# A change to a kernel

A Trainium2 kernel in raw Bass. Each change is traced through the code before it is run; then its result is given, and at the end why.

## The kernel

This version passes the check below. Parts that the changes do not touch are left out, as marked.

~~~python
from contextlib import ExitStack
import numpy as np
import concourse.bass as bass
from concourse import mybir
F32 = mybir.dt.float32
BF16 = mybir.dt.bfloat16
ALU = mybir.AluOpType
ACT = mybir.ActivationFunctionType
AX = mybir.AxisListType
P = 128
TPB = 2
ROWS = 257
HEADS_A, DIM_A, FEAT = 16, 8, 64
GH = 8
HEADS, DH, WIN = 8, 64, 64
UH = 4
EPS_LN, EPS_A = 1e-5, 1e-6
MASKED = -2.0 ** 100
# ... lines 19 to 32 left out
def window_masks():
# ... lines 34 to 36 left out
    before = np.where(i > j, MASKED, 0.0)
    odd = np.concatenate([before, own], 1)
    even = np.concatenate([own, before], 1)
    first = np.concatenate([own, np.full((WIN, WIN), MASKED)], 1)
    both = [np.concatenate([first, odd], 0), np.concatenate([even, odd], 0)]
# ... lines 42 to 49 left out
def build(nc, x, w_qkv, w_out, b_out, rf, wqkv, q_scale, k_scale, wo, ln_g, ln_b, w1, b1, w2, b2, out,
          upto=5):
    B, N, D = x.shape
    assert N == TPB * P and D == P
    L, _, QKV = wqkv.shape
    INNER = QKV // 3
# ... lines 56 to 65 left out
    with ExitStack() as ctx:
        def sb(name, shape, dt=F32):
            return ctx.enter_context(nc.sbuf_tensor(name, shape, dt))
        def sem(name):
            return ctx.enter_context(nc.semaphore(name))
        x1_d = nc.dram_tensor("x1_d", [B, N, D], F32, kind="Internal").ap()
        y_d = [nc.dram_tensor(f"y{n}_d", [B, ROWS, D], F32, kind="Internal").ap() for n in range(2 * L)]
        ident = sb("ident", [P, P])
# ... lines 74 to 87 left out
        wo_s = sb("wo_s", [P, L, INNER // P, D])
# ... lines 89 to 97 left out
        bank = [pairs[n // 2][:, 512 * (n % 2):512 * (n % 2) + 512] for n in range(8)]
# ... lines 99 to 107 left out
        def load(eng, dst, src):
            eng.dma_start(dst, src).then_inc(w_in, 16)
            n_w[0] += 16
        block = ctx.enter_context(nc.Block())
        def setup_sync(sp):
# ... lines 113 to 141 left out
            for n in range(2 * L):
                sp.dma_start(y_d[n][:, 0, :], zrow[:, :]).then_inc(zero_out, 16)
        def setup_gpsimd(pool):
            nc.gpsimd.memset(ident[:], 0.0).then_inc(set_c, 1)
# ... lines 146 to 149 left out
        def setup_vector(dve):
# ... lines 151 to 153 left out
            nc.vector.tensor_copy(ident_b[:], ident[:]).then_inc(set_done, 1)
# ... lines 155 to 167 left out
            nc.vector.memset(vt[:], 1.0).then_inc(set_done, 1)
            nc.vector.memset(ve[:], 1.0).then_inc(set_done, 1)
        N_SET = 1 + 4 * L + 4 + 4
        def setup_tensor(pe):
            pe.wait_ge(set_c, 2)
            pe.wait_ge(w_in, n_w[0])
            for c in range(4):
                nc.tensor.transpose(bank[c][:, 0:P], wq_raw[:, c, :], ident[:]).then_inc(set_ps, 1)
        def setup_done(eng):
            eng.wait_ge(set_done, N_SET)
            eng.wait_ge(set_c, 3)
            eng.wait_ge(w_in, n_w[0])
# ... lines 180 to 212 left out
        FT = 2 * TPB
        f_h = sb("f_h", [P, 2, FT, D])
        f_y = sb("f_y", [P, 2, FT, D])
        f_x1 = sb("f_x1", [P, 2, FT, D])
# ... lines 217 to 233 left out
        yt = sb("yt", [P, 2, TPB, D])
        hT = sb("hT", [P, N])
# ... lines 236 to 245 left out
        qrot = sb("qrot", [P, TPB, INNER])
        krot = sb("krot", [P, TPB, INNER])
        qT = sb("qT", [P, TPB, 4, P])
        kT = sb("kT", [P, 4, TPB, P])
        vt = sb("vt", [P, 2, TPB, HEADS, DH + 1])
        ve = sb("ve", [P, 2, HEADS, DH + 1])
        mx = sb("mx", [P, 2, UH])
        nb = sb("nb", [P, 2, UH])
        pr = sb("pr", [P, 2, UH, P])
        pT = sb("pT", [P, 2, UH, P])
# ... lines 256 to 266 stand in the diff
        def until(eng, s, v):
            if isinstance(v, int) and v <= 0:
                return
            eng.wait_ge(s, v)
        def apart(eng):
            eng.sem_inc(passed, 1)
        def inv_std(pool, ve, rs, mv, stats_ready, v, ve_sem, rs_sem):
            until(pool, stats_ready, v)
            apart(pool)
            nc.gpsimd.tensor_scalar(ve, mv, EPS_LN, None, ALU.add).then_inc(ve_sem, 1)
            pool.wait_ge(ve_sem, v)
            nc.gpsimd.tensor_tensor(rs, ve, half_neg[:, 0:ve.shape[-1]], ALU.pow).then_inc(rs_sem, 1)
        def stats(dve, src, st, mv, tiles, st_sem, v, mv_sem):
            for t in range(tiles):
                nc.vector.bn_stats(st[:, t, :], src[:, t, :]).then_inc(st_sem, 1)
# ... lines 282 to 299 left out
        def par_of(i, odd):
            return i % 2 if isinstance(i, int) else int(odd)
        def a_sync(sp, i, ahead, now, behind, odd=True):
# ... lines 303 to 318 left out
        def a_pool(pool, i, ahead, now, behind, odd=True):
# ... lines 320 to 322 left out
            if behind:
                n = i - 1
                inv_std(pool, a_ve2[:], a_rs2[:], a_mv2[:, :, 1], A["mv2"], n + 1, A["ve2"], A["rs2"])
                pool.wait_ge(A["yn"], n + 1)
                pool.wait_ge(A[f"xr_in{1 - p}"], 16 * half_count(n))
                until(pool, A[f"out{1 - p}"], 32 * (half_count(n) - 1))
                nc.gpsimd.tensor_tensor(a_x1[:, 1 - p], a_y2[:], xr[:, 1 - p], ALU.add).then_inc(A["x1"], 1)
                inv_std(pool, a_ve3[:], a_rs3[:], a_mv3[:, :, 1], A["mv3"], n + 1, A["ve3"], A["rs3"])
        def a_act(act, i, ahead, now, behind, odd=True):
# ... lines 332 to 339 left out
            if now:
                act.wait_ge(A["xT_ps"], i + 1)
                nc.scalar.copy(a_xT[:], bank[6][:, 0:N]).then_inc(A["xT"], 1)
# ... lines 343 to 363 left out
            if behind:
                act.wait_ge(A["oT_ps"], n + 1)
                nc.scalar.copy(a_oT[:], bank[6][:, 0:N]).then_inc(A["oT"], 1)
# ... lines 367 to 371 left out
        def a_pe(pe, i, ahead, now, behind, odd=True):
# ... lines 373 to 426 left out
            if behind:
# ... lines 428 to 433 left out
                m.then_inc(A["o_ps"], 1)
                pe.wait_ge(A["o"], n + 1)
                pe.wait_ge(A["v"], i + 1 if now else i)
                for t in range(TPB):
                    m = nc.tensor.transpose(bank[6][:, t * P:(t + 1) * P], a_o[:, t, :], ident[:])
                m.then_inc(A["oT_ps"], 1)
                pe.wait_ge(A["oT"], n + 1)
# ... lines 441 to 443 left out
                m.then_inc(A["w_ps"], 1)
# ... lines 445 to 450 left out
        def a_dve(dve, i, ahead, now, behind, odd=True):
            p = par_of(i, odd)
            n = i - 1
            if ahead:
                dve.wait_ge(A[f"x_in{1 - p}"], 16 * half_count(i + 1))
# ... lines 456 to 465 left out
            if ahead:
                dve.wait_ge(A["rs"], i + 2)
# ... lines 468 to 473 left out
                dve.sem_inc(A["xn"], 1)
            if behind:
                o = bank[7][:, 160:448].rearrange("p (h c) -> p h c", c=9)
                rd = a_rd[:].rearrange("p t h -> p (t h)")
                dve.wait_ge(A["o_ps"], n + 1)
                nc.vector.tensor_scalar(rd, o[:, :, 8], EPS_A, None, ALU.add).then_inc(A["rd"], 1)
# ... lines 480 to 486 left out
                dve.wait_ge(A["w_ps"], n + 1)
                nc.vector.tensor_tensor(a_y[:], bank[6][:, N:2 * N].rearrange("p (t d) -> p t d", d=D),
                                        bout[:].unsqueeze(1).broadcast_to([P, TPB, D]), ALU.add).then_inc(A["y"], 1)
# ... lines 490 to 495 left out
                j.then_inc(A["yn"], 1)
# ... lines 497 to 499 left out
                until(dve, A[f"out{1 - p}"], 32 * (half_count(n) - 1))
                for t in range(TPB):
                    j = normal(a_yo[:, 1 - p], a_x1[:, 1 - p], a_mv3, a_rs3, t)
                j.then_inc(A["yo"], 1)
# ... lines 504 to 510 stand in the diff
                until(sp, T["hT_ps"], 2 * (n - 1))
                for c, row in ((0, 1), (1, 0)):
                    sp.dma_start(hs[:, p, :, 64 * c:64 * c + 64],
                                 y_d[2 * l][bass.ds(i, 1), row:row + N, 64 * c:64 * c + 64].rearrange(
                                     "b (t p) d -> p (b t) d", p=P)).then_inc(T[f"h_in{p}"], 16)
            if behind:
                b = i - 1
                n = l * B + b
# ... lines 519 to 531 stand in the diff
                for t in range(TPB):
                    pool.wait_ge(T["ss"], 2 * n + t + 1)
                    apart(pool)
                    nc.gpsimd.tensor_scalar(ss[:, p, t, :], ss[:, p, t, :], 1e-24, None, ALU.max
                                            ).then_inc(T["ssm"], 1)
                    pool.wait_ge(T["ssm"], 2 * n + t + 1)
# ... lines 538 to 541 left out
                    rotary(nc.gpsimd, pool, qraw[:, t, :], m1q, m2q, qrot[:, t, :], l, 0, t, T["qm"],
                           2 * (2 * n + t + 1), T["qT_ps"], 2 * (n - 1) + t + 1 if not isinstance(n, int) or n else 0,
                           T["qrot"])
        def rotary(on, eng, src, m1, m2, dst, l, a, t, m_sem, m_count, read_sem, read_count, done):
# ... lines 546 to 551 left out
                sin = ltab[:, l, a + 1, t, 32 * c:32 * c + 32].unsqueeze(1).broadcast_to([P, HEADS, DH // 2])
                on.tensor_tensor(d4[:, :, c, :], s4[:, :, 1 - c, :], sin, ALU.mult).then_inc(m_sem, 1)
# ... lines 554 to 560 stand in the diff
            def exps(u):
                act.wait_ge(T["nb"], 4 * n + u + 1)
                until(act, T["pT_ps"], 4 * n + u - 1)
                for j in range(UH):
                    h = 2 * j + u % 2
                    e = nc.scalar.activation(pr[:, u % 2, j, :], bank[u % 2][:, j * P:(j + 1) * P], ACT.Exp,
                                             bias=nb[:, u % 2, j:j + 1], scale=rr[:, 1 - p, u // 2, h:h + 1])
                e.then_inc(T["p"], 1)
            def qk_in(t):
                act.wait_ge(T["q_ps"], 2 * n1 + t + 1)
                until(act, T["qrot"], 2 * (n1 - 1) + t + 1 if not isinstance(n1, int) or n1 else 0)
                nc.scalar.copy(qraw[:, t, :], bank[6 + t][:])
                until(act, T["ss"], 2 * n1 + t)
                nc.scalar.activation(sq[:, 0:INNER], bank[6 + t][:], ACT.Square).then_inc(T["q"], 1)
                act.wait_ge(T["k_ps"], 2 * n1 + t + 1)
                until(act, T["kn"], 2 * (n1 - 1) + t + 1 if not isinstance(n1, int) or n1 else 0)
                nc.scalar.copy(kraw[:, t, :], bank[7 - t][:])
                nc.scalar.activation(sq[:, INNER:], bank[7 - t][:], ACT.Square).then_inc(T["k"], 1)
            def v_in(t):
                act.wait_ge(T["v_ps"], 2 * n1 + t + 1)
                until(act, T["o_ps"], 4 * (n1 - 1))
                v = bank[6 + t][:].rearrange("p (h d) -> p h d", d=DH)
# ... lines 583 to 625 stand in the diff
            def peak(u):
                dve.wait_ge(T["s_ps"], 4 * n + u + 1)
# ... lines 628 to 632 left out
                                               in1=rr[:, 1 - p, u // 2, u % 2:HEADS:2], op0=ALU.mult, op1=ALU.mult
                                               ).then_inc(T["nb"], 1)
# ... lines 635 to 647 stand in the diff
            def squares(t):
                dve.wait_ge(T["k"], 2 * n1 + t + 1)
                nc.vector.tensor_reduce(ss[:, p, t, :], sq[:].rearrange("p (h d) -> p h d", d=DH), AX.X, ALU.add
                                        ).then_inc(T["ss"], 1)
            def keys(t):
                dve.wait_ge(T["rr"], 2 * n1 + t + 1)
                until(dve, T["krot"], 2 * n1 + t)
                nc.vector.tensor_tensor(kn[:].rearrange("p (h d) -> p h d", d=DH),
                                        kraw[:, t, :].rearrange("p (h d) -> p h d", d=DH),
                                        rr[:, p, t, HEADS:].unsqueeze(2).broadcast_to([P, HEADS, DH]), ALU.mult
                                        ).then_inc(T["kn"], 1)
# ... lines 659 to 701 stand in the diff
            def turn(src, t, b, into):
                for j in range(4):
                    m = nc.tensor.transpose(bank[b][:, j * P:(j + 1) * P], src[:, t, j * P:(j + 1) * P], ident[:])
                m.then_inc(into, 1)
            def project(t):
                pe.wait_ge(T["hT"], 2 * n1 + t + 1)
                if t == 0:
                    until(pe, T["k"], 2 * n1)
                else:
                    pe.wait_ge(T["k"], 2 * n1 + 1)
                nc.tensor.matmul(bank[6 + t][:], hT[:, t * P:(t + 1) * P], wqkv_s[:, l, 0:INNER],
                                 start=True, stop=True).then_inc(T["q_ps"], 1)
                until(pe, T["v"], 2 * n1 + t)
                nc.tensor.matmul(bank[7 - t][:], hT[:, t * P:(t + 1) * P], wqkv_s[:, l, INNER:2 * INNER],
                                 start=True, stop=True).then_inc(T["k_ps"], 1)
                pe.wait_ge(T["q"], 2 * n1 + t + 1)
                nc.tensor.matmul(bank[6 + t][:], hT[:, t * P:(t + 1) * P], wqkv_s[:, l, 2 * INNER:],
                                 start=True, stop=True).then_inc(T["v_ps"], 1)
            def scores(u):
                t, b = u // 2, bank[u % 2]
                pe.wait_ge(T["qT"], 2 * n + t + 1)
                pe.wait_ge(T["kT"], 2 * n + t + 1)
                until(pe, T["p"], 4 * n + u - 1)
                nc.tensor.matmul(b[:], ident_b[:], masks[:, t, :], start=True, stop=False, skip_group_check=True)
                for j in range(UH):
                    r, c = 64 * (u % 2), j
                    own = kT[r:r + 64, c, 1 - t, :]
                    for w in range(2):
                        q = qT[r:r + 64, t, c, 64 * w:64 * w + 64]
# ... lines 731 to 733 left out
                        elif t == 0:
                            nc.tensor.matmul(o[:, 0:64], q, own[:, 0:64], start=False, stop=True,
                                             skip_group_check=True)
                        else:
                            both = kT[r:r + 64, c, :, :].rearrange("p t (w k) -> p (t w) k", k=64)[:, 0:4:3, :]
                            nc.tensor.matmul(o, q, both, start=False, stop=True, skip_group_check=True)
# ... lines 740 to 843 stand in the diff
            m = l * M + i
            until(sp, G["xn"], 1 * (m - 1))
            until(sp, G["yb"], 1 * (m - 1))
            if l == L - 1:
                until(sp, G["o"], i - 1)
            for k in range(2):
                b = 2 * i + k
                tt = slice(TPB * k, TPB * k + TPB)
                for c, row in ((0, 1), (1, 0)):
                    sp.dma_start(f_h[:, p, tt, 64 * c:64 * c + 64],
                                 y_d[2 * l + 1][bass.ds(b, 1), row:row + N, 64 * c:64 * c + 64].rearrange(
                                     "b (t p) d -> p (b t) d", p=P)).then_inc(G[f"in{p}"], 16)
                sp.dma_start(f_y[:, p, tt, :], y_d[2 * l + 1][bass.ds(b, 1), 1:ROWS, :].rearrange(
                    "b (t p) d -> p (b t) d", p=P)).then_inc(G[f"in{p}"], 16)
                if l == L - 1:
                    sp.dma_start(f_x1[:, p, tt, :], x1_d[bass.ds(b, 1)].rearrange("b (t p) d -> p (b t) d", p=P)
                                 ).then_inc(G[f"in{p}"], 16)
        def f_in_count(l, i):
            return 96 * (M // 2 * l) + (96 if l < L - 1 else 128) * half_count(i)
        def f_store(sp, l, i, odd=False):
            p = par_of(i, odd)
            m = l * M + i
            src, ready = (f_o, "o") if l == L - 1 else (f_yn, "yn")
            until(sp, G[ready], i + 1 if l == L - 1 else m + 1)
            for k in range(2):
                tt = slice(TPB * k, TPB * k + TPB)
                if l == L - 1:
                    dst = out[bass.ds(2 * i + k, 1)]
                else:
                    dst = y_d[2 * l + 2][bass.ds(2 * i + k, 1), 1:ROWS, :]
                sp.dma_start(dst.rearrange("b (t p) d -> p (b t) d", p=P), src[:, p, tt, :]
                             ).then_inc(G[f"out{p}"], 16)
        def f_pool(pool, l, i, odd=False):
            p = par_of(i, odd)
            m = l * M + i
            inv_std(pool, f_ve[:], f_rs[:], f_mv[:, :, 1], G["mv"], m + 1, G["ve"], G["rs"])
            until(pool, G["yn"], m - 1)
            nc.gpsimd.tensor_tensor(f_yb[:, p], f_y[:, p], b2_s[:, l, :].unsqueeze(1).broadcast_to([P, FT, D]),
                                    ALU.add).then_inc(G["yb"], 1)
        def f_pool_end(pool, l, i, odd=False):
            if l == L - 1:
                p = par_of(i, odd)
                inv_std(pool, f_ve2[:], f_rs2[:], f_mv2[:, :, 1], G["mv2"], i + 1, G["ve2"], G["rs2"])
                pool.wait_ge(G["ln"], i + 1)
                until(pool, G[f"out{p}"], 32 * (M // 2 * l) + 32 * (half_count(i) - 1))
                nc.gpsimd.tensor_tensor(f_o[:, p], f_ln[:], f_x1[:, p], ALU.add).then_inc(G["o"], 1)
        def f_act(act, l, i, odd=False):
            m = l * M + i
            for c in range(HC):
                w = HW[c]
                act.wait_ge(G["g_ps"], HC * m + c + 1)
                until(act, G["u"], HC * m + c - 1)
                nc.scalar.activation(f_g[0:w, c % 2, :], bank[2 + c % 2][0:w, :], ACT.Gelu,
                                     bias=b1_s[0:w, l, 1, c:c + 1]).then_inc(G["g"], 1)
        def f_dve_in(dve, l, i, odd=False):
            p = par_of(i, odd)
            m = l * M + i
            dve.wait_ge(G[f"in{p}"], f_in_count(l, i))
            until(dve, G["rs"], m)
            stats(dve, f_h[:, p], f_st, f_mv, FT, G["st"], FT * (m + 1), G["mv"])
            dve.wait_ge(G["rs"], m + 1)
            until(dve, G["hT_ps"], m)
            for t in range(FT):
                j = normal(f_xn, f_h[:, p], f_mv, f_rs, t)
            j.then_inc(G["xn"], 1)
        def f_dve_turned(dve, l, i, odd=False):
            p = par_of(i, odd)
            m = l * M + i
            dve.wait_ge(G["hT_ps"], m + 1)
            until(dve, G["a_ps"], HC * (m - 1))
            nc.vector.tensor_scalar(f_hT[:, p, :], bank[0][:], lngb[:, l, 0:1], lngb[:, l, 1:2], ALU.mult, ALU.add
                                    ).then_inc(G["hT"], 1)
        def f_dve_gate(dve, l, i, odd=False):
            p = par_of(i, odd)
            m = l * M + i
            until(dve, G["w_ps"], m - 1)
            for c in range(HC):
                w = HW[c]
                dve.wait_ge(G["g"], HC * m + c + 1)
                dve.wait_ge(G["a_ps"], HC * m + c + 1)
                nc.vector.scalar_tensor_tensor(out=f_u[0:w, p, c, :], in0=bank[4 + c % 2][0:w, :],
                                               scalar=b1_s[0:w, l, 0, c:c + 1], in1=f_g[0:w, c % 2, :],
                                               op0=ALU.add, op1=ALU.mult).then_inc(G["u"], 1)
        def f_dve_out(dve, l, i, odd=False):
            p = par_of(i, odd)
            m = l * M + i
            dve.wait_ge(G["yb"], m + 1)
            dve.wait_ge(G["w_ps"], m + 1)
# ... lines 932 to 935 left out
            nc.vector.tensor_tensor(f_yn[:, p].rearrange("p t d -> p (t d)"), f_yb[:, p].rearrange("p t d -> p (t d)"),
                                    bank[6 + p][:], ALU.add).then_inc(G["yn"], 1)
            if l == L - 1:
                dve.wait_ge(G["yn"], m + 1)
# ... lines 940 to 946 left out
        def f_pe_turn(pe, l, i, odd=False):
            m = l * M + i
            pe.wait_ge(G["xn"], m + 1)
            until(pe, G["hT"], m)
            for t in range(FT):
                j = nc.tensor.transpose(bank[0][:, t * P:(t + 1) * P], f_xn[:, t, :], ident[:])
            j.then_inc(G["hT_ps"], 1)
        def f_pe_up(pe, l, i, odd=False):
            p = par_of(i, odd)
            m = l * M + i
            pe.wait_ge(G["hT"], m + 1)
            for c in range(HC):
                w = HW[c]
                k = HC * m + c
                until(pe, G["g"], k - 1 if c else k)
                nc.tensor.matmul(bank[2 + c % 2][0:w, :], w1_s[:, l, HID + c * P:HID + c * P + w], f_hT[:, p, :],
                                 start=True, stop=True).then_inc(G["g_ps"], 1)
                until(pe, G["u"], k - 1 if c else k)
                nc.tensor.matmul(bank[4 + c % 2][0:w, :], w1_s[:, l, c * P:c * P + w], f_hT[:, p, :],
                                 start=True, stop=True).then_inc(G["a_ps"], 1)
        def f_pe_down(pe, l, i, odd=False):
            p = par_of(i, odd)
            m = l * M + i
            pe.wait_ge(G["u"], HC * (m + 1))
            until(pe, G["yn"], m - 1)
            for t in range(FT):
                for c in range(HC):
# ... lines 974 to 987 stand in the diff
        def _(sp):
            setup_sync(sp)
            steps(sp, lambda *a, **k: a_sync(sp, *a, **k))
            for p in range(2):
                sp.wait_ge(A[f"out{p}"], 16 * B)
            sp.wait_ge(zero_out, 16 * 2 * L)
# ... lines 994 to 1012 stand in the diff
        @block.gpsimd
        def _(pool):
            setup_gpsimd(pool)
            setup_done(pool)
            steps(pool, lambda *a, **k: a_pool(pool, *a, **k))
            for l in range(L):
# ... lines 1019 to 1029 stand in the diff
            steps(act, lambda *a, **k: a_act(act, *a, **k))
            for l in range(L):
# ... lines 1032 to 1039 stand in the diff
            setup_done(dve)
            steps(dve, lambda *a, **k: a_dve(dve, *a, **k))
            for l in range(L):
# ... lines 1043 to 1057 stand in the diff
            setup_done(pe)
            steps(pe, lambda *a, **k: a_pe(pe, *a, **k))
            for l in range(L):
# ... lines 1061 to 1072 stand in the diff
def kernel(**inputs):
    import numpy as _np
    import concourse.bacc as _bacc
# ... lines 1076 to 1088 left out
~~~

## The check

Each version is built for the chip and then run in the instruction-level simulator with its race detector on. The run must end, and the outputs must be finite and agree with the reference within bounds. A version can fail by a data race, a semaphore race, a deadlock, NaN or inf, wrong values, a read of memory that it has not written, or a refusal by the build. The simulator fills memory that was never written with NaN and refuses most reads of bytes that still belong to an earlier tile.

## Change 1, to the kernel above

~~~diff
--- before.py
+++ after.py
@@ -256,11 +256,11 @@
         rl = sb("rl", [P, 2, UH])
         ot = sb("ot", [P, TPB, INNER])
         oT = sb("oT", [P, TPB, 4, P])
-        yn = sb("yn", [P, TPB, D])
+        yn = sb("yn", [P, 2, TPB, D])
         T = {k: sem("T_" + k) for k in (
             "h_in0", "h_in1", "y_in0", "y_in1", "hT_ps", "hT", "q_ps", "k_ps", "v_ps", "q", "k", "v", "ss", "rr",
             "kn", "km", "krot", "qm", "qrot", "qT_ps", "qT", "kT_ps", "kT", "s_ps", "mx", "nb", "p", "pT_ps", "pTa",
-            "pTb", "o_ps", "rl", "o", "oT_ps", "oT", "w_ps", "yn", "out", "ssm")}
+            "pTb", "o_ps", "rl", "o", "oT_ps", "oT", "w_ps", "yn", "out0", "out1", "ssm")}
         G = {k: sem("F_" + k) for k in (
             "in0", "in1", "st", "mv", "ve", "rs", "xn", "hT_ps", "hT", "g_ps", "a_ps", "g", "u", "yb", "w_ps", "yn",
             "st2", "mv2", "ve2", "rs2", "ln", "o", "out0", "out1")}
@@ -504,7 +504,7 @@
         def half_count(n):
             return n // 2 + 1
         MASK_FIRST = True
-        def t_sync(sp, l, i, now, behind, odd=True):
+        def t_sync(sp, l, i, now, behind, tail, odd=True):
             p = par_of(i, odd)
             if now:
                 n = l * B + i
@@ -519,13 +519,13 @@
                 until(sp, T["yn"], 2 * (n - 1))
                 sp.dma_start(yt[:, 1 - p], y_d[2 * l][bass.ds(b, 1), 1:ROWS, :].rearrange(
                     "b (t p) d -> p (b t) d", p=P)).then_inc(T[f"y_in{1 - p}"], 16)
-        def t_store(sp, l, i, odd=True):
-            b = i - 1
-            n = l * B + b
-            sp.wait_ge(T["yn"], 2 * (n + 1))
-            sp.dma_start(y_d[2 * l + 1][bass.ds(b, 1), 1:ROWS, :].rearrange("b (t p) d -> p (b t) d", p=P), yn[:]
-                         ).then_inc(T["out"], 16)
-        def t_pool(pool, l, i, now, behind, odd=True):
+            if tail:
+                b = i - 2
+                n = l * B + b
+                sp.wait_ge(T["yn"], 2 * (n + 1))
+                sp.dma_start(y_d[2 * l + 1][bass.ds(b, 1), 1:ROWS, :].rearrange("b (t p) d -> p (b t) d", p=P),
+                             yn[:, p]).then_inc(T[f"out{p}"], 16)
+        def t_pool(pool, l, i, now, behind, tail, odd=True):
             p = par_of(i, odd)
             if now:
                 n = l * B + i
@@ -554,7 +554,7 @@
             eng.wait_ge(m_sem, m_count)
             until(eng, read_sem, read_count)
             on.tensor_tensor(dst, m1[:], m2[:], ALU.add).then_inc(done, 1)
-        def t_act(act, l, i, now, behind, odd=True):
+        def t_act(act, l, i, now, behind, tail, odd=True):
             p = par_of(i, odd)
             n1 = l * B + i
             n = n1 - 1
@@ -583,43 +583,44 @@
                 nc.scalar.copy(vt[:, p, t, :, 0:DH], v)
                 r = 64 * (1 - t)
                 nc.scalar.copy(ve[r:r + 64, p, :, 0:DH], v[r:r + 64]).then_inc(T["v"], 1)
-            if behind:
-                for t in range(TPB):
-                    act.wait_ge(T["qT_ps"], 2 * n + t + 1)
-                    nc.scalar.copy(qT[:, t].rearrange("p j n -> p (j n)"), bank[2][:]).then_inc(T["qT"], 1)
+            def turned_q(t):
+                act.wait_ge(T["qT_ps"], 2 * n + t + 1)
+                nc.scalar.copy(qT[:, t].rearrange("p j n -> p (j n)"), bank[2][:]).then_inc(T["qT"], 1)
+            def turned_p(u):
+                act.wait_ge(T["pT_ps"], 4 * n + u + 1)
+                until(act, T["o_ps"], 4 * n + u - 1)
+                nc.scalar.copy(pT[:, 1].rearrange("p j n -> p (j n)"), bank[3][:]).then_inc(T["pTb"], 1)
+            def turned_o(k, t):
+                act.wait_ge(T["oT_ps"], 2 * k + t + 1)
+                nc.scalar.copy(oT[:, t].rearrange("p j n -> p (j n)"), bank[2][:]).then_inc(T["oT"], 1)
             if now:
                 for t in range(TPB):
                     act.wait_ge(T["hT_ps"], 2 * n1 + t + 1)
                     until(act, T["v_ps"], 2 * n1 - 1 + t)
                     nc.scalar.copy(hT[:, t * P:(t + 1) * P], bank[2 + t][:, 0:P]).then_inc(T["hT"], 1)
             if behind:
+                turned_q(0)
+            if now:
+                qk_in(0)
+                v_in(0)
+            if tail:
+                turned_o(n - 1, 1)
+            if behind:
                 exps(0)
-            if now:
-                qk_in(0)
-            if behind:
                 exps(1)
-            if now:
-                v_in(0)
+                turned_q(1)
+            if now:
+                qk_in(1)
+            if behind:
+                turned_p(1)
+            if now:
+                v_in(1)
             if behind:
                 exps(2)
-                act.wait_ge(T["pT_ps"], 4 * n + 2)
-                until(act, T["o_ps"], 4 * n)
-                nc.scalar.copy(pT[:, 1].rearrange("p j n -> p (j n)"), bank[3][:]).then_inc(T["pTb"], 1)
-            if now:
-                qk_in(1)
-            if behind:
+                turned_o(n, 0)
                 exps(3)
-            if now:
-                v_in(1)
-            if behind:
-                act.wait_ge(T["oT_ps"], 2 * n + 1)
-                nc.scalar.copy(oT[:, 0].rearrange("p j n -> p (j n)"), bank[3][:]).then_inc(T["oT"], 1)
-                act.wait_ge(T["pT_ps"], 4 * n + 4)
-                act.wait_ge(T["o_ps"], 4 * n + 2)
-                nc.scalar.copy(pT[:, 1].rearrange("p j n -> p (j n)"), bank[2][:]).then_inc(T["pTb"], 1)
-                act.wait_ge(T["oT_ps"], 2 * n + 2)
-                nc.scalar.copy(oT[:, 1].rearrange("p j n -> p (j n)"), bank[2][:]).then_inc(T["oT"], 1)
-        def t_dve(dve, l, i, now, behind, odd=True):
+                turned_p(3)
+        def t_dve(dve, l, i, now, behind, tail, odd=True):
             p = par_of(i, odd)
             n1 = l * B + i
             n = n1 - 1
@@ -635,13 +636,14 @@
             def turned(u):
                 dve.wait_ge(T["pT_ps"], 4 * n + u + 1)
                 until(dve, T["o_ps"], 4 * n + u - 1)
-                nc.vector.tensor_copy(pT[:, 0].rearrange("p j n -> p (j n)"), bank[2][:]).then_inc(T["pTa"], 1)
-            def divide(u):
+                nc.vector.tensor_copy(pT[:, 0].rearrange("p j n -> p (j n)"), bank[2 + u // 2][:]
+                                      ).then_inc(T["pTa"], 1)
+            def divide(k, u):
                 o = bank[4 + u % 2][:, 0:UH * (DH + 1)].rearrange("p (j d) -> p j d", d=DH + 1)
-                dve.wait_ge(T["o_ps"], 4 * n + u + 1)
+                dve.wait_ge(T["o_ps"], 4 * k + u + 1)
                 nc.vector.reciprocal(rl[:, u % 2, :], o[:, :, DH]).then_inc(T["rl"], 1)
-                dve.wait_ge(T["rl"], 4 * n + u + 1)
-                until(dve, T["oT_ps"], 2 * (n - 1) + u // 2 + 1)
+                dve.wait_ge(T["rl"], 4 * k + u + 1)
+                until(dve, T["oT_ps"], 2 * (k - 1) + u // 2 + 1)
                 nc.vector.tensor_tensor(ot[:, u // 2].rearrange("p (j c d) -> p j c d", c=2, d=DH)[:, :, u % 2, :],
                                         o[:, :, 0:DH], rl[:, u % 2, :].unsqueeze(2).broadcast_to([P, UH, DH]),
                                         ALU.mult).then_inc(T["o"], 1)
@@ -659,43 +661,46 @@
                 dve.wait_ge(T["kn"], 2 * n1 + t + 1)
                 rotary(nc.vector, dve, kn[:], m1k, m2k, krot[:, t, :], l, 2, t, T["km"], 2 * (2 * n1 + t + 1),
                        T["kT_ps"], 2 * (n1 - 1) + t + 1 if not isinstance(n1, int) or n1 else 0, T["krot"])
-            def residual(t):
+            def residual(k, t, q):
                 if t == 0:
-                    dve.wait_ge(T[f"y_in{1 - p}"], 16 * half_count(n))
-                    until(dve, T["out"], 16 * n)
-                dve.wait_ge(T["w_ps"], 2 * n + t + 1)
-                nc.vector.tensor_tensor(yn[:, t, :], yt[:, 1 - p, t, :], bank[3][:, 0:D], ALU.add
+                    dve.wait_ge(T[f"y_in{q}"], 16 * half_count(k))
+                    until(dve, T[f"out{q}"], 16 * (half_count(k) - 1))
+                dve.wait_ge(T["w_ps"], 2 * k + t + 1)
+                nc.vector.tensor_tensor(yn[:, q, t, :], yt[:, q, t, :], bank[2 + t][:, 0:D], ALU.add
                                         ).then_inc(T["yn"], 1)
-            if behind:
-                for t in range(TPB):
-                    dve.wait_ge(T["kT_ps"], 2 * n + t + 1)
-                    nc.vector.tensor_copy(kT[:, :, 1 - t, :], bank[3][:].rearrange("p (j n) -> p j n", n=P)
-                                          ).then_inc(T["kT"], 1)
+            def turned_k(t):
+                dve.wait_ge(T["kT_ps"], 2 * n + t + 1)
+                nc.vector.tensor_copy(kT[:, :, 1 - t, :], bank[3][:].rearrange("p (j n) -> p j n", n=P)
+                                      ).then_inc(T["kT"], 1)
+            if tail:
+                divide(n - 1, 3)
+            if behind:
+                turned_k(0)
                 peak(0)
+            if tail:
+                residual(n - 1, 1, p)
+            if now:
+                squares(0)
+            if behind:
                 peak(1)
+                turned_k(1)
                 turned(0)
             if now:
-                squares(0)
+                keys(0)
+            if behind:
+                divide(n, 0)
+            if now:
+                squares(1)
             if behind:
                 peak(2)
-            if now:
-                keys(0)
-            if behind:
-                divide(0)
+                divide(n, 1)
                 peak(3)
                 turned(2)
-                divide(1)
-            if now:
-                squares(1)
-            if behind:
-                divide(2)
-                residual(0)
+                residual(n, 0, 1 - p)
+                divide(n, 2)
             if now:
                 keys(1)
-            if behind:
-                divide(3)
-                residual(1)
-        def t_pe(pe, l, i, now, behind, odd=True):
+        def t_pe(pe, l, i, now, behind, tail, odd=True):
             p = par_of(i, odd)
             n1 = l * B + i
             n = n1 - 1
@@ -740,104 +745,117 @@
                 m.then_inc(T["s_ps"], 1)
             def turn_p(u):
                 pe.wait_ge(T["p"], 4 * n + u + 1)
-                b = (2, 3, 2, 2)[u]
                 if u == 0:
-                    pe.wait_ge(T["hT"], 2 * n1 + 1 if now else 2 * n1)
+                    pe.wait_ge(T["qT"], 2 * n + 2)
                 elif u == 1:
-                    pe.wait_ge(T["hT"], 2 * n1 + 2 if now else 2 * n1)
+                    pe.wait_ge(T["kT"], 2 * n + 2)
                 elif u == 2:
-                    pe.wait_ge(T["pTa"], 2 * n + 1)
+                    pe.wait_ge(T["pTb"], 2 * n + 1)
                 else:
                     pe.wait_ge(T["pTa"], 2 * n + 2)
                 for j in range(UH):
-                    m = nc.tensor.transpose(bank[b][:, j * P:(j + 1) * P], pr[:, u % 2, j, :], ident[:])
+                    m = nc.tensor.transpose(bank[2 + (u > 0)][:, j * P:(j + 1) * P], pr[:, u % 2, j, :], ident[:])
                 m.then_inc(T["pT_ps"], 1)
-            def weigh(u):
+            def weigh(k, u, q):
                 t, b = u // 2, bank[4 + u % 2]
-                pe.wait_ge(T["pTb" if u % 2 else "pTa"], 2 * n + u // 2 + 1)
-                pe.wait_ge(T["v"], 2 * n + 2)
-                until(pe, T["o"], 4 * n + u - 1)
+                pe.wait_ge(T["pTb" if u % 2 else "pTa"], 2 * k + u // 2 + 1)
+                pe.wait_ge(T["v"], 2 * k + 2)
+                until(pe, T["o"], 4 * k + u - 1)
                 apart(pe)
                 for j in range(UH):
                     h = 2 * j + u % 2
                     o = b[:, j * (DH + 1):(j + 1) * (DH + 1)]
                     if t == 0:
-                        nc.tensor.matmul(o[0:64], pT[0:64, u % 2, j, 0:64], vt[0:64, 1 - p, 0, h, :],
+                        nc.tensor.matmul(o[0:64], pT[0:64, u % 2, j, 0:64], vt[0:64, q, 0, h, :],
                                          start=True, stop=True)
                     else:
-                        nc.tensor.matmul(o[0:64], pT[:, u % 2, j, 0:64], ve[:, 1 - p, h, :], start=True, stop=True)
-                    m = nc.tensor.matmul(o[64:128], pT[:, u % 2, j, 64:128], vt[:, 1 - p, t, h, :],
+                        nc.tensor.matmul(o[0:64], pT[:, u % 2, j, 0:64], ve[:, q, h, :], start=True, stop=True)
+                    m = nc.tensor.matmul(o[64:128], pT[:, u % 2, j, 64:128], vt[:, q, t, h, :],
                                          start=True, stop=True)
                 m.then_inc(T["o_ps"], 1)
-            def turn_o(t):
-                pe.wait_ge(T["o"], 4 * n + 2 * t + 2)
+            def turn_o(k, t):
+                pe.wait_ge(T["o"], 4 * k + 2 * t + 2)
                 if t == 0:
-                    pe.wait_ge(T["pTb"], 2 * n + 1)
+                    pe.wait_ge(T["pTa"], 2 * k + 1)
+                elif behind:
+                    pe.wait_ge(T["qT"], 2 * n + 1)
                 else:
-                    pe.wait_ge(T["pTb"], 2 * n + 2)
-                turn(ot, t, 3 - t, T["oT_ps"])
-            def out_project(t):
-                pe.wait_ge(T["oT"], 2 * n + t + 1)
+                    pe.wait_ge(T["yn"], 2 * k + 1)
+                turn(ot, t, 2, T["oT_ps"])
+            def out_project(k, t):
+                pe.wait_ge(T["oT"], 2 * k + t + 1)
                 if t == 1:
-                    pe.wait_ge(T["yn"], 2 * n + 1)
+                    if behind:
+                        pe.wait_ge(T["kT"], 2 * n + 1)
+                    else:
+                        pe.wait_ge(T["pTb"], 2 * k + 2)
                 for c in range(4):
-                    m = nc.tensor.matmul(bank[3][:, 0:D], oT[:, t, c, :], wo_s[:, l, c, :],
+                    m = nc.tensor.matmul(bank[2 + t][:, 0:D], oT[:, t, c, :], wo_s[:, l, c, :],
                                          start=(c == 0), stop=(c == 3))
                 m.then_inc(T["w_ps"], 1)
-            if behind:
-                for t in range(TPB):
-                    pe.wait_ge(T["qrot"], 2 * n + t + 1)
-                    if t == 0:
-                        until(pe, T["oT"], 2 * n)
-                    else:
-                        pe.wait_ge(T["qT"], 2 * n + 1)
-                    turn(qrot, t, 2, T["qT_ps"])
-                    pe.wait_ge(T["krot"], 2 * n + t + 1)
-                    if t == 0:
-                        until(pe, T["yn"], 2 * n)
-                    else:
-                        pe.wait_ge(T["kT"], 2 * n + 1)
-                    turn(krot, t, 3, T["kT_ps"])
+            def turn_qk(t):
+                pe.wait_ge(T["qrot"], 2 * n + t + 1)
+                if t == 0 and now:
+                    pe.wait_ge(T["hT"], 2 * n1 + 2)
+                elif t == 0:
+                    pe.wait_ge(T["yn"], 2 * n - 1)
+                    pe.wait_ge(T["pTb"], 2 * n)
+                elif tail:
+                    pe.wait_ge(T["yn"], 2 * n)
+                else:
+                    pe.wait_ge(T["qT"], 2 * n + 1)
+                    pe.wait_ge(T["kT"], 2 * n + 1)
+                turn(qrot, t, 2, T["qT_ps"])
+                pe.wait_ge(T["krot"], 2 * n + t + 1)
+                turn(krot, t, 3, T["kT_ps"])
             if now:
                 pe.wait_ge(T[f"h_in{p}"], 32 * half_count(n1))
-                for t in range(TPB):
-                    if t == 0:
-                        until(pe, T["qT"], 2 * n1)
-                    else:
-                        until(pe, T["kT"], 2 * n1)
+                if behind:
+                    until(pe, T["yn"], 2 * n - 1)
+                    until(pe, T["pTb"], 2 * n)
+                else:
+                    until(pe, T["yn"], 2 * n1)
+                for t in range(TPB):
                     nc.tensor.transpose(bank[2 + t][:, 0:P], hs[:, p, t, :], ident[:]).then_inc(T["hT_ps"], 1)
+            if tail:
+                weigh(n - 1, 3, p)
+            if behind:
+                turn_qk(0)
+            if now:
+                project(0)
+            if tail:
+                turn_o(n - 1, 1)
             if behind:
                 scores(0)
-            if now:
-                project(0)
+            if tail:
+                out_project(n - 1, 1)
             if behind:
                 scores(1)
+                turn_qk(1)
+            if now:
+                project(1)
+            if behind:
                 turn_p(0)
+                turn_p(1)
+                weigh(n, 0, 1 - p)
                 scores(2)
-                turn_p(1)
-                weigh(0)
-            if now:
-                project(1)
-            if behind:
+                weigh(n, 1, 1 - p)
+                turn_o(n, 0)
                 scores(3)
                 turn_p(2)
-                weigh(1)
-                turn_o(0)
+                out_project(n, 0)
+                weigh(n, 2, 1 - p)
                 turn_p(3)
-                weigh(2)
-                out_project(0)
-                weigh(3)
-                turn_o(1)
-                out_project(1)
         def t_steps(eng, step):
-            step(0, True, False)
-            step(1, True, True)
-            step(2, True, True)
+            step(0, True, False, False)
+            step(1, True, True, False)
+            step(2, True, True, True)
             with eng.Fori(3, B - 2, 2) as i:
-                step(i, True, True)
-                step(i + 1, True, True, odd=False)
-            step(B - 1, True, True)
-            step(B, False, True)
+                step(i, True, True, True)
+                step(i + 1, True, True, True, odd=False)
+            step(B - 1, True, True, True)
+            step(B, False, True, True)
+            step(B + 1, False, False, True)
         M = B // 2
         def f_sync(sp, l, i, odd=False, load_next=True):
             p = par_of(i, odd)
@@ -974,14 +992,24 @@
                     j = nc.tensor.matmul(bank[6 + p][:, t * P:(t + 1) * P], f_u[0:HW[c], p, c, t * P:(t + 1) * P],
                                          w2_s[0:HW[c], l, c, :], start=(c == 0), stop=(c == HC - 1))
             j.then_inc(G["w_ps"], 1)
-        def in_loop(eng, first, body, last):
-            first()
-            body(1, True)
-            body(2, False)
-            with eng.Fori(3, M - 2, 2) as i:
-                body(i, True)
-                body(i + 1, False)
-            last()
+        def f_steps(eng, load, up, turn, down, normalise=None):
+            def step(i, odd):
+                def part(f, d):
+                    k = i + d
+                    if f and not (isinstance(k, int) and not 0 <= k < M):
+                        f(k, odd=odd ^ (d % 2 == 1))
+                part(load, 3)
+                part(up, 0)
+                part(turn, 1)
+                part(down, -1)
+                part(normalise, 2)
+            for i in range(-3, 3):
+                step(i, i % 2 == 1)
+            with eng.Fori(3, M - 4, 2) as i:
+                step(i, True)
+                step(i + 1, False)
+            for i in range(M - 3, M + 1):
+                step(i, i % 2 == 1)
         def phase(eng, k):
             eng.wait_ge(phase_end, k)
         @block.sync
@@ -994,19 +1022,12 @@
             sp.sem_inc(phase_end, 1)
             for l in range(L):
                 phase(sp, 2 * l + 1)
-                def t_step(i, now, behind, odd=True):
-                    t_sync(sp, l, i, now, behind, odd)
-                    if behind:
-                        t_store(sp, l, i, odd)
-                t_steps(sp, t_step)
-                sp.wait_ge(T["out"], 16 * B * (l + 1))
+                t_steps(sp, lambda *a, **k: t_sync(sp, l, *a, **k))
+                for p in range(2):
+                    sp.wait_ge(T[f"out{p}"], 8 * B * (l + 1))
                 sp.sem_inc(phase_end, 1)
                 phase(sp, 2 * l + 2)
-                def both(i, odd=False):
-                    f_sync(sp, l, i + 1, not odd)
-                    f_store(sp, l, i, odd)
-                in_loop(sp, lambda: (f_sync(sp, l, 0), f_sync(sp, l, 1), f_store(sp, l, 0)), both,
-                        lambda: f_store(sp, l, M - 1))
+                f_steps(sp, lambda i, **k: f_sync(sp, l, i, **k), None, None, lambda i, **k: f_store(sp, l, i, **k))
                 for p in range(2):
                     sp.wait_ge(G[f"out{p}"], 32 * (M // 2) * (l + 1))
                 sp.sem_inc(phase_end, 1)
@@ -1019,11 +1040,8 @@
                 phase(pool, 2 * l + 1)
                 t_steps(pool, lambda *a, **k: t_pool(pool, l, *a, **k))
                 phase(pool, 2 * l + 2)
-                def both(i, odd=False):
-                    f_pool(pool, l, i + 1, not odd)
-                    f_pool_end(pool, l, i, odd)
-                in_loop(pool, lambda: (f_pool(pool, l, 0), f_pool(pool, l, 1), f_pool_end(pool, l, 0)), both,
-                        lambda: f_pool_end(pool, l, M - 1))
+                f_steps(pool, None, None, None, lambda i, **k: f_pool_end(pool, l, i, **k),
+                        lambda i, **k: f_pool(pool, l, i, **k))
         @block.scalar
         def _(act):
             setup_done(act)
@@ -1032,8 +1050,7 @@
                 phase(act, 2 * l + 1)
                 t_steps(act, lambda *a, **k: t_act(act, l, *a, **k))
                 phase(act, 2 * l + 2)
-                in_loop(act, lambda: f_act(act, l, 0), lambda i, odd: f_act(act, l, i, odd),
-                        lambda: f_act(act, l, M - 1))
+                f_steps(act, None, lambda i, **k: f_act(act, l, i, **k), None, None)
         @block.vector
         def _(dve):
             setup_vector(dve)
@@ -1043,15 +1060,9 @@
                 phase(dve, 2 * l + 1)
                 t_steps(dve, lambda *a, **k: t_dve(dve, l, *a, **k))
                 phase(dve, 2 * l + 2)
-                def both(i, odd=False, ahead=True):
-                    if ahead:
-                        f_dve_in(dve, l, i + 1, not odd)
-                    f_dve_gate(dve, l, i, odd)
-                    if ahead:
-                        f_dve_turned(dve, l, i + 1, not odd)
-                    f_dve_out(dve, l, i, odd)
-                in_loop(dve, lambda: (f_dve_in(dve, l, 0), f_dve_turned(dve, l, 0), both(0)), both,
-                        lambda: both(M - 1, True, ahead=False))
+                f_steps(dve, None, lambda i, **k: f_dve_gate(dve, l, i, **k),
+                        lambda i, **k: f_dve_turned(dve, l, i, **k), lambda i, **k: f_dve_out(dve, l, i, **k),
+                        lambda i, **k: f_dve_in(dve, l, i, **k))
         @block.tensor
         def _(pe):
             setup_tensor(pe)
@@ -1061,12 +1072,8 @@
                 phase(pe, 2 * l + 1)
                 t_steps(pe, lambda *a, **k: t_pe(pe, l, *a, **k))
                 phase(pe, 2 * l + 2)
-                def both(i, odd=False, ahead=True):
-                    f_pe_up(pe, l, i, odd)
-                    if ahead:
-                        f_pe_turn(pe, l, i + 1, not odd)
-                    f_pe_down(pe, l, i, odd)
-                in_loop(pe, lambda: (f_pe_turn(pe, l, 0), both(0)), both, lambda: both(M - 1, True, ahead=False))
+                f_steps(pe, None, lambda i, **k: f_pe_up(pe, l, i, **k), lambda i, **k: f_pe_turn(pe, l, i, **k),
+                        lambda i, **k: f_pe_down(pe, l, i, **k))
 _INS = ["L0_attn_x", "L0_attn_w_qkv", "L0_attn_w_out", "L0_attn_b_out", "L0_attn_random_features", "L0_ffn_wqkv",
         "L0_ffn_q_scale", "L0_ffn_k_scale", "L0_ffn_wo", "L0_ffn_ln_g", "L0_ffn_ln_b", "L0_ffn_w1", "L0_ffn_b1",
         "L0_ffn_w2", "L0_ffn_b2"]
~~~

### Trace

**Step 1. Hunks in order.**
- `yn` gains a parity axis; `T["out"]` becomes `out0`/`out1`.
- `t_sync` absorbs the store under `tail`, for tile i-2.
- `t_act` is reordered: `turned_q`, `turned_p`, `turned_o`; banks 2 and 3.
- `t_dve` is reordered: `divide(k,u)`, `residual(k,t,q)`, `turned_k`; `turned` reads `bank[2 + u // 2]`.
- `t_pe`: new bank waits, and `weigh(3)`, `turn_o(1)`, `out_project(1)` move one step later.
- `t_steps` gains a third flag and a step B+1.
- `in_loop` becomes `f_steps`: load at +3, up at 0, turn at +1, down at -1, normalise at +2.
- Each engine's calls to `f_steps` follow, with `f_sync` as load and `f_store` as down on sync.

**Step 2. `yn` and its store.** `residual(k,t,q)` writes `yn[:, q, t, :]` after `out{q}` reaches `16 * (half_count(k) - 1)`. For k=0 that is 0; for k=2 it is 16, one earlier even store; for k=5 it is 32, tiles 1 and 3. The store at step i takes b=i-2 from `yn[:, p]`, the same parity, after `yn` >= 2(n+1). The residual's wait leaves at most one store in flight per semaphore. With an even tile count each parity makes B/2 stores per layer, so `8 * B * (l + 1)` matches.

**Step 3. Banks 2 and 3 on PE, middle step, n=n1-1.** Do the writes overtake readers?
- hs transposes wait `yn` >= 2n-1 (`residual(n-1,0)` has read bank 2) and `pTb` >= 2n (`turned_p(3)` has read bank 3).
- `turn_qk(0)` waits `hT` >= 2n1+2, which frees both banks.
- `turn_o(n-1,1)` into bank 2 waits `qT` >= 2n+1.
- `out_project(n-1,1)` into bank 3 waits `kT` >= 2n+1.
- `turn_qk(1)` waits `yn` >= 2n, so bank 3 is read; bank 2 was covered by the earlier `oT` >= 2n.
- `turn_p(0)` waits `qT` >= 2n+2, `turn_p(1)` waits `kT` >= 2n+2.
- `turn_o(n,0)` waits `pTa` >= 2n+1, `turn_p(2)` waits `pTb` >= 2n+1, `out_project(n,0)` follows `oT` >= 2n+1, and `turn_p(3)` waits `pTa` >= 2n+2.

Each write has a wait on the last reader of its bank.

**Step 4. Value buffers.** `weigh(n-1,3,p)` now reads `vt[:, p]` in the step whose `v_in` rewrites parity p. `v_in` has `until(act, T["o_ps"], 4 * (n1 - 1))`, that is 4n, which counts exactly that `weigh`. On PE it stands before `project(0)`, so the wait can be met.

**Step 5. Can the attention step stall?** PE runs `weigh(n-1,3)` on last step's `pTb`, then `turn_qk(0)` on last step's `qrot` and `krot`, then `project(0)`. ACT does hT, `turned_q(0)`, `qk_in(0)`, `v_in(0)`, then `turned_o(n-1,1)`, whose transpose PE issues right after `project(0)`. DVE does `divide(n-1,3)`, `turned_k(0)`, `peak(0)`, then `residual(n-1,1)`, fed by `out_project(n-1,1)`. `squares(0)` then gives the `ss` that `qk_in(1)` needs. `turned(0)` needs `turn_p(0)`, which needs only `exps(0)` and `turned_q(1)`, besides `project(1)` before it. `divide(n,1)` precedes `peak(3)` on DVE, while `turn_o(n,0)` precedes `scores(3)` on PE; these agree. `exps(2)`, `turned_o(n,0)`, `exps(3)`, `turned_p(3)` meet `turn_p(2)`, `out_project(n,0)`, `turn_p(3)` in a consistent order. No cycle appears.

**Step 6. Edges.** At i=1 `tail` is false, so `turn_qk(1)` waits `qT` and `kT` >= 2n+1. At i=B, `turn_qk(0)` takes the `elif t == 0` branch with `yn` and `pTb`. At i=B+1, k=n-1 is the last tile; `turn_o` waits `yn` >= 2k+1 and `out_project` waits `pTb` >= 2k+2, both already owed by step B. `until` skips the values at or below 0 in layer 0. The attention phase drains.

**Step 7. `f_steps` range and parity.** Explicit steps run -3..2, the loop covers 3..M-4 in pairs for even M, and the end covers M-3..M. `part` drops integer k outside 0..M-1. `odd ^ (d % 2 == 1)` flips for 3, 1 and -1 and keeps parity for 0 and 2. The value of M is in lines left out or inputs; a loop written this way presupposes M of at least 8.

**Step 8. Sync's order in the feed-forward phase.** At step i sync issues `part(load, 3)`, then `part(down, -1)`: the load of tile i+3 before the store of tile i-1. Does any wait of that load depend on that store? For any layer it waits `until(sp, G["xn"], 1 * (m - 1))` and the same on `yb`, which ask for tile i+1. `f_pool` of tile i+1 waits `until(pool, G["yn"], m - 1)`, tile i-1's sum. In a layer that is not the last, whether that sum waits on a store stands in lines 932 to 935, left out; the question is not rested on them.

**Step 9. The last layer.** There the load also executes `if l == L - 1: until(sp, G["o"], i - 1)`, with i the tile being loaded. Step 1 of `f_steps` loads tile 4, so sync waits for `o` >= 3: tiles 0, 1 and 2 finished by `f_pool_end`. Steps -3 to 0 loaded tiles 0 to 3 and stored nothing, since down at step 0 is tile -1. Tile 3 needed only `o` >= 2, tiles 0 and 1, and their `out{p}` thresholds are just the base from earlier layers, so that load proceeds.

For tile 2, `f_pool_end` has `until(pool, G[f"out{p}"], 32 * (M // 2 * l) + 32 * (half_count(i) - 1))`. With i=2, `half_count(2) - 1` is 1, so it needs `out0` at base + 32. Those 32 come only from `f_store` of tile 0, two DMAs of 16 each. That store is the down part of sync's step 1, behind the load of tile 4 in the same instruction stream.

So sync waits for `o` of tile 2, gpsimd waits for the store of tile 0, and the store stands behind sync's wait. The Trainium skill's DMA page says a semaphore wait happens on the issuing sequencer before dispatch, so the later store cannot slip past.

**Step 10. Is there an escape?** `G["o"]` is incremented only by `f_pool_end`, once per tile, in the last layer. The increments of `out0` printed here are in `f_store`. Before the change sync loaded tile i+1 and then stored tile i; the load asked for `o` of tile i-1, whose own wait named tile i-3, already stored. Moving the load to +3 while the store moves to -1 closes the loop. Tile 4 exists whenever M is at least 5, and `l == L - 1` occurs for every L.

**Step 11. Forecast.** The attention rewrite closes on every wait checked. The feed-forward pipeline of the last layer stops on every schedule: sync on `o` >= 3, gpsimd on `out0`, and the other engines run dry behind them. No earlier fault was found, so a deadlock is expected.

Verdict before the run: it deadlocks (chance of passing: 4 in 100).

### Result

The version deadlocked.

~~~text
DeadlockException: Deadlock detected!
simulate(): machine quiescent with 10 timeline(s) still parked — deadlock:
  Core 0: DVE waits for SP, SP waits for PL, PL waits for DVE.
  The program has branches, so an instruction said to be still to come may never run.
  Core 0: DVE is stuck at I-4831 (EventSemaphore, just before kernel.py:281): F_in0 (Sem193) is 896 and must be >= 1024. SP I-608 (DMACopy, kernel.py:871) would add 16, but SP is stuck at it; 23 more instructions would add to it.
  Core 0: SP is stuck at I-608 (DMACopy, kernel.py:871): F_o (Sem214) is 0 and must be >= 1. PL I-1452 (TensorTensor, kernel.py:907) would add 1, but comes 8 instructions after I-1439, where PL is stuck; 7 more instructions would add to it.
  Core 0: PL is stuck at I-1439 (EventSemaphore, just before kernel.py:276): F_mv (Sem196) is 18 and must be >= 19. DVE I-4841 (BNStatsAggregate, kernel.py:285) would add 1, but comes 9 instructions after I-4831, where DVE is stuck; 5 more instructions would add to it.
  Core 0: ACT is stuck at I-2847 (Activation, kernel.py:914): F_u (Sem205) is 51 and must be >= 52. DVE I-4851 (TensorScalarPtr, kernel.py:942) would add 1, but comes 16 instructions after I-4831, where DVE is stuck; 20 more instructions would add to it.
  Core 0: PE is stuck at I-8454 (Matmult, kernel.py:983): F_u (Sem205) is 51 and must be >= 52. DVE I-4851 (TensorScalarPtr, kernel.py:942) would add 1, but comes 16 instructions after I-4831, where DVE is stuck; 20 more instructions would add to it.
~~~

## Trying a fix

Step 9 picks the right wait but places the stop too late. SP's line wants `F_o` >= 1 and finds 0: the load of tile 2, not tile 4. DVE's line wants `F_in0` 1024 and finds 896, and Pool's wants `F_mv` 19 and finds 18, also tile 2 if l is 1 and M is 16. `until(sp, G["o"], i - 1)` holds that load for `f_pool_end` of tile 0, since both use one `f_x1` half. `f_steps` puts `normalise` of tile 2 in step 0, before `down` of tile 0 in step 1, so DVE and Pool await the load first. Only `f_x1` needs `o`. A repair can take it out of the early load and count it separately; the sync stream's free `up` slot suits, needing no more buffer space.

~~~diff
--- before.py
+++ after.py
@@ -264,5 +264,5 @@
         G = {k: sem("F_" + k) for k in (
             "in0", "in1", "st", "mv", "ve", "rs", "xn", "hT_ps", "hT", "g_ps", "a_ps", "g", "u", "yb", "w_ps", "yn",
-            "st2", "mv2", "ve2", "rs2", "ln", "o", "out0", "out1")}
+            "st2", "mv2", "ve2", "rs2", "ln", "o", "out0", "out1", "x1_in0", "x1_in1")}
         def until(eng, s, v):
             if isinstance(v, int) and v <= 0:
@@ -863,6 +863,4 @@
             until(sp, G["xn"], 1 * (m - 1))
             until(sp, G["yb"], 1 * (m - 1))
-            if l == L - 1:
-                until(sp, G["o"], i - 1)
             for k in range(2):
                 b = 2 * i + k
@@ -874,9 +872,15 @@
                 sp.dma_start(f_y[:, p, tt, :], y_d[2 * l + 1][bass.ds(b, 1), 1:ROWS, :].rearrange(
                     "b (t p) d -> p (b t) d", p=P)).then_inc(G[f"in{p}"], 16)
-                if l == L - 1:
+        def f_x1_in(sp, l, i, odd=False):
+            if l == L - 1:
+                p = par_of(i, odd)
+                until(sp, G["o"], i - 1)
+                for k in range(2):
+                    b = 2 * i + k
+                    tt = slice(TPB * k, TPB * k + TPB)
                     sp.dma_start(f_x1[:, p, tt, :], x1_d[bass.ds(b, 1)].rearrange("b (t p) d -> p (b t) d", p=P)
-                                 ).then_inc(G[f"in{p}"], 16)
+                                 ).then_inc(G[f"x1_in{p}"], 16)
         def f_in_count(l, i):
-            return 96 * (M // 2 * l) + (96 if l < L - 1 else 128) * half_count(i)
+            return 96 * (M // 2 * l) + 96 * half_count(i)
         def f_store(sp, l, i, odd=False):
             p = par_of(i, odd)
@@ -904,4 +908,5 @@
                 inv_std(pool, f_ve2[:], f_rs2[:], f_mv2[:, :, 1], G["mv2"], i + 1, G["ve2"], G["rs2"])
                 pool.wait_ge(G["ln"], i + 1)
+                pool.wait_ge(G[f"x1_in{p}"], 32 * half_count(i))
                 until(pool, G[f"out{p}"], 32 * (M // 2 * l) + 32 * (half_count(i) - 1))
                 nc.gpsimd.tensor_tensor(f_o[:, p], f_ln[:], f_x1[:, p], ALU.add).then_inc(G["o"], 1)
@@ -1028,5 +1033,6 @@
                 sp.sem_inc(phase_end, 1)
                 phase(sp, 2 * l + 2)
-                f_steps(sp, lambda i, **k: f_sync(sp, l, i, **k), None, None, lambda i, **k: f_store(sp, l, i, **k))
+                f_steps(sp, lambda i, **k: f_sync(sp, l, i, **k), lambda i, **k: f_x1_in(sp, l, i, **k), None,
+                        lambda i, **k: f_store(sp, l, i, **k))
                 for p in range(2):
                     sp.wait_ge(G[f"out{p}"], 32 * (M // 2) * (l + 1))
~~~

The early load now waits only on `xn` and `yb`. The `f_x1` load of tile i waits for `o` of tile i-2, which the previous step's store already awaited, and precedes the `f_pool_end` that reads it. Its own semaphores count 32 per tile and half; `in{p}` counts 96 in every layer. The risks are two more semaphores, an unprinted user of `f_x1` or `in{p}`, and last-layer waits in left-out lines that the first stop hid. A pass is likely. Chance of passing: 85 in 100.

The patched version passed the check.

The run confirms that the stop is gone and that nothing behind it fails the check; the patched version was not run on a chip. The patch cures the fault: the old `o` wait is now placed on `f_x1` alone, and Pool's new wait on `x1_in{p}` takes over the guard that `in{p}` gave to `f_x1`. It gives up loading `f_x1` three steps ahead: that load now comes in the tile's own step, while `f_h` and `f_y` keep the longer distance. The printed code shows no second place to mend.

## Why change 1 failed

The rule comes from the code: each engine executes its waits in its own stream order, so a load must not wait for an increment that stands, on some engine, behind work that needs that load.

The kernel before the change had the same wait, but there `first` ran `f_pool_end(pool, l, 0)` before `body(1, True)` reached `f_pool` of tile 2. The cycle is in the emitted program, so a chip would hang too (not run).

The trace in hindsight. The outcome was reached by a wrong cycle. Step 9 found the deciding wait, `until(sp, G["o"], i - 1)`, but followed it at tile 4 against a store.

Step 9 is false in "Steps -3 to 0 loaded tiles 0 to 3" and "so that load proceeds": sync stops at tile 2, since `f_pool_end(0)` stands behind `f_pool(2)`. Its conclusion "So sync waits for `o` of tile 2, gpsimd waits for the store of tile 0" and step 11's "sync on `o` >= 3, gpsimd on `out0`" are false for this run: the message shows SP at `F_o` >= 1 and PL at `F_mv` >= 19.

The store cycle at tile 4 follows from the code but was never reached. The patched version lacks it, as its early load no longer waits for `o`.

The first run got past the attention phases and the earlier feed-forward, which settles steps 3 to 6 for deadlock and step 8's doubt over left-out lines. The patched version's pass bears them out for races and values as well.

To carry over. When a change lengthens a software pipeline's load distance, take each wait in the load and find, from the first prologue trip on, where every engine in the chain issues the awaited increment; check that nothing earlier in that engine's stream needs the blocked load.
